# Start-up of the attention phase: first tile handled per batch row, split load semaphores, PE and ACT warm-up work, earlier constant memsets

A Trainium2 kernel in raw Bass, reviewed for correctness before it was run.

## The reference

~~~python
import numpy as np
import jax
import jax.numpy as jnp
def _softmax(x, axis=-1):
    return jax.nn.softmax(x, axis=axis)
def _gelu(x):
    return jax.nn.gelu(x, approximate=True)
def _silu(x):
    return jax.nn.silu(x)
def _sigmoid(x):
    return jax.nn.sigmoid(x)
def _layernorm(x, axis=-1, eps=1e-05):
    m = jnp.mean(x, axis=axis, keepdims=True)
    v = jnp.var(x, axis=axis, keepdims=True)
    return (x - m) / jnp.sqrt(v + eps)
def _scatter_add(tgt, idx, src, axis=0):
    return tgt.at[idx].add(src)
def _segment_sum(src, seg, n):
    return jax.ops.segment_sum(src, seg, n)
kernel_name = 'mk_xattn_ffn_d1_seqx_r4_4fec20'
def setup_inputs(seed: int=0):
    np.random.seed(seed)
    _w = jnp.asarray
    def _rec_inputs():
        import jax
        import jax.numpy as jnp
        _rk = jax.random.key(seed)
        x = 0.002226 + 0.9996 * jax.random.normal(jax.random.fold_in(_rk, 1), (2, 1024, 256), jnp.float32)
        _lenS = 1024 - jax.random.randint(jax.random.fold_in(_rk, 7), (2,), 0, max(1, 1024 // 4) + 1, jnp.int32)
        _lenS2 = 64 - jax.random.randint(jax.random.fold_in(_rk, 8), (2,), 0, max(1, 64 // 4) + 1, jnp.int32)
        _ctx_1024P = jax.random.normal(jax.random.fold_in(_rk, 11), (2, 16, 256), jnp.float32)
        _ctx_1024c = jax.random.dirichlet(jax.random.fold_in(_rk, 511), 0.3 * jnp.ones((16,), jnp.float32), (2, 64))
        _ctx_1024t = jnp.einsum('bsk,bkd->bsd', _ctx_1024c, _ctx_1024P)
        _ctx_1024t = _ctx_1024t * jax.lax.rsqrt(jnp.mean(jnp.square(_ctx_1024t)) + 1e-12) * 0.953939
        ctx_1024 = -7.10856e-05 + 0.999911 * (_ctx_1024t + 0.3 * jax.random.normal(jax.random.fold_in(_rk, 611), (2, 64, 256), jnp.float32))
        _validS = jnp.arange(1024)[None, :] < _lenS[:, None]
        _validS2 = jnp.arange(64)[None, :] < _lenS2[:, None]
        _causal = jnp.tril(jnp.ones((1024, 1024), dtype=bool))
        mask_BxS2_bk0 = jnp.logical_not(jnp.broadcast_to(_validS2[:, :], (2, 64)))
        return (x, ctx_1024, mask_BxS2_bk0)
    x, ctx_1024, mask_BxS2_bk0 = _rec_inputs()
    def _L0_xattn_setup():
        import jax, jax.numpy as jnp
        import numpy as np
        DIM, DIM_HEAD, HEADS, SCALE = (256, 64, 8, 8.0)
        INNER = DIM_HEAD * HEADS
        LN_EPS = 1e-05
        L2_EPS = 1e-12
        def layer_norm(x, w, b):
            mu = jnp.mean(x, axis=-1, keepdims=True)
            var = jnp.mean(jnp.square(x - mu), axis=-1, keepdims=True)
            return (x - mu) * jax.lax.rsqrt(var + LN_EPS) * w + b
        def l2norm(t):
            n = jnp.sqrt(jnp.sum(jnp.square(t), axis=-1, keepdims=True))
            return t / jnp.maximum(n, L2_EPS)
        key = jax.random.key(seed)
        ks = jax.random.split(key, 8)
        b, n, m = (8, 2048, 64)
        x = jax.random.normal(ks[0], (b, n, DIM), dtype=jnp.float32)
        latents = jax.random.normal(ks[1], (b, m, DIM), dtype=jnp.float32)
        mask = jax.random.randint(ks[2], (b, n), 0, 2) > 0
        Wq = jax.random.normal(ks[3], (DIM, INNER), dtype=jnp.float32) * DIM ** (-0.5)
        Wkv = jax.random.normal(ks[4], (DIM, 2 * INNER), dtype=jnp.float32) * DIM ** (-0.5)
        Wo = jax.random.normal(ks[5], (INNER, DIM), dtype=jnp.float32) * INNER ** (-0.5)
        return {'x': x, 'latents': latents, 'mask': mask, 'ln_x_w': jnp.ones((DIM,)), 'ln_x_b': jnp.zeros((DIM,)), 'ln_l_w': jnp.ones((DIM,)), 'ln_l_b': jnp.zeros((DIM,)), 'Wq': Wq, 'Wkv': Wkv, 'q_scale': jnp.ones((DIM_HEAD,)), 'k_scale': jnp.ones((DIM_HEAD,)), 'Wo': Wo, 'ln_o_w': jnp.ones((DIM,)), 'ln_o_b': jnp.zeros((DIM,))}
    _L0_xattn_all = _L0_xattn_setup()
    _L0_xattn_in = {k: v for k, v in _L0_xattn_all.items() if k in ('ln_x_w', 'ln_x_b', 'ln_l_w', 'ln_l_b', 'Wq', 'Wkv', 'q_scale', 'k_scale', 'Wo', 'ln_o_w', 'ln_o_b')}
    del _L0_xattn_all
    def _L0_ffn_setup():
        import jax, jax.numpy as jnp
        import numpy as np
        B, S, D = (4, 1024, 256)
        H = 1024
        RH = 256
        E = 16
        K = 2
        NS = 1
        def _swiglu(x, w1, w2, w3):
            return jax.nn.silu(x @ w1) * (x @ w2) @ w3
        key = jax.random.key(seed)
        ks = jax.random.split(key, 9)
        s = 0.02
        return {'x': jax.random.normal(ks[0], (B, S, D), dtype=jnp.float32), 'router_w': jax.random.normal(ks[1], (D, E), dtype=jnp.float32) * s, 'expert_bias': jnp.zeros((E,), dtype=jnp.float32), 'shared_w1': jax.random.normal(ks[2], (NS, D, H), dtype=jnp.float32) * s, 'shared_w2': jax.random.normal(ks[3], (NS, D, H), dtype=jnp.float32) * s, 'shared_w3': jax.random.normal(ks[4], (NS, H, D), dtype=jnp.float32) * s, 'routed_w1': jax.random.normal(ks[5], (E, D, RH), dtype=jnp.float32) * s, 'routed_w2': jax.random.normal(ks[6], (E, D, RH), dtype=jnp.float32) * s, 'routed_w3': jax.random.normal(ks[7], (E, RH, D), dtype=jnp.float32) * s}
    _L0_ffn_all = _L0_ffn_setup()
    _L0_ffn_in = {k: v for k, v in _L0_ffn_all.items() if k in ('router_w', 'expert_bias', 'shared_w1', 'shared_w2', 'shared_w3', 'routed_w1', 'routed_w2', 'routed_w3')}
    del _L0_ffn_all
    return {'x': x, 'ctx_1024': ctx_1024, 'mask_BxS2_bk0': mask_BxS2_bk0, 'L0_xattn_ln_x_w': _L0_xattn_in['ln_x_w'], 'L0_xattn_ln_x_b': _L0_xattn_in['ln_x_b'], 'L0_xattn_ln_l_w': _L0_xattn_in['ln_l_w'], 'L0_xattn_ln_l_b': _L0_xattn_in['ln_l_b'], 'L0_xattn_Wq': _L0_xattn_in['Wq'], 'L0_xattn_Wkv': _L0_xattn_in['Wkv'], 'L0_xattn_q_scale': _L0_xattn_in['q_scale'], 'L0_xattn_k_scale': _L0_xattn_in['k_scale'], 'L0_xattn_Wo': _L0_xattn_in['Wo'], 'L0_xattn_ln_o_w': _L0_xattn_in['ln_o_w'], 'L0_xattn_ln_o_b': _L0_xattn_in['ln_o_b'], 'L0_ffn_router_w': _L0_ffn_in['router_w'], 'L0_ffn_expert_bias': _L0_ffn_in['expert_bias'], 'L0_ffn_shared_w1': _L0_ffn_in['shared_w1'], 'L0_ffn_shared_w2': _L0_ffn_in['shared_w2'], 'L0_ffn_shared_w3': _L0_ffn_in['shared_w3'], 'L0_ffn_routed_w1': _L0_ffn_in['routed_w1'], 'L0_ffn_routed_w2': _L0_ffn_in['routed_w2'], 'L0_ffn_routed_w3': _L0_ffn_in['routed_w3']}
def reference(x, ctx_1024, mask_BxS2_bk0, L0_xattn_ln_x_w, L0_xattn_ln_x_b, L0_xattn_ln_l_w, L0_xattn_ln_l_b, L0_xattn_Wq, L0_xattn_Wkv, L0_xattn_q_scale, L0_xattn_k_scale, L0_xattn_Wo, L0_xattn_ln_o_w, L0_xattn_ln_o_b, L0_ffn_router_w, L0_ffn_expert_bias, L0_ffn_shared_w1, L0_ffn_shared_w2, L0_ffn_shared_w3, L0_ffn_routed_w1, L0_ffn_routed_w2, L0_ffn_routed_w3):
    import jax
    import jax.numpy as jnp
    def _L0_xattn_ref(x, latents, mask, ln_x_w, ln_x_b, ln_l_w, ln_l_b, Wq, Wkv, q_scale, k_scale, Wo, ln_o_w, ln_o_b):
        import jax, jax.numpy as jnp
        import numpy as np
        DIM, DIM_HEAD, HEADS, SCALE = (256, 64, 8, 8.0)
        INNER = DIM_HEAD * HEADS
        LN_EPS = 1e-05
        L2_EPS = 1e-12
        def layer_norm(x, w, b):
            mu = jnp.mean(x, axis=-1, keepdims=True)
            var = jnp.mean(jnp.square(x - mu), axis=-1, keepdims=True)
            return (x - mu) * jax.lax.rsqrt(var + LN_EPS) * w + b
        def l2norm(t):
            n = jnp.sqrt(jnp.sum(jnp.square(t), axis=-1, keepdims=True))
            return t / jnp.maximum(n, L2_EPS)
        b, n, _ = x.shape
        m = latents.shape[1]
        x = layer_norm(x, ln_x_w, ln_x_b)
        latents = layer_norm(latents, ln_l_w, ln_l_b)
        q = latents @ Wq
        kv_input = jnp.concatenate([x, latents], axis=1)
        kv = kv_input @ Wkv
        k, v = jnp.split(kv, 2, axis=-1)
        def to_heads(t):
            return t.reshape(t.shape[0], t.shape[1], HEADS, DIM_HEAD).transpose(0, 2, 1, 3)
        q, k, v = map(to_heads, (q, k, v))
        q = l2norm(q) * q_scale
        k = l2norm(k) * k_scale
        sim = jnp.einsum('bhid,bhjd->bhij', q, k) * SCALE
        full_mask = jnp.concatenate([mask, jnp.ones((b, m), dtype=bool)], axis=1)[:, None, None, :]
        max_neg = -jnp.finfo(sim.dtype).max
        sim = jnp.where(full_mask, sim, max_neg)
        attn = jax.nn.softmax(sim.astype(jnp.float32), axis=-1).astype(sim.dtype)
        out = jnp.einsum('bhij,bhjd->bhid', attn, v)
        out = out.transpose(0, 2, 1, 3).reshape(b, m, INNER)
        return layer_norm(out @ Wo, ln_o_w, ln_o_b)
    def _L0_ffn_ref(x, router_w, expert_bias, shared_w1, shared_w2, shared_w3, routed_w1, routed_w2, routed_w3):
        import jax, jax.numpy as jnp
        import numpy as np
        B, S, D = (4, 1024, 256)
        H = 1024
        RH = 256
        E = 16
        K = 2
        NS = 1
        def _swiglu(x, w1, w2, w3):
            return jax.nn.silu(x @ w1) * (x @ w2) @ w3
        shared_out = jnp.sum(jax.vmap(lambda w1, w2, w3: _swiglu(x, w1, w2, w3))(shared_w1, shared_w2, shared_w3), axis=0)
        scores = jax.nn.sigmoid(x @ router_w)
        sel_scores = scores + expert_bias
        _, top_idx = jax.lax.top_k(sel_scores, K)
        top_scores = jnp.take_along_axis(scores, top_idx, axis=-1)
        gates = jnp.sum(jax.nn.one_hot(top_idx, E, dtype=scores.dtype) * top_scores[..., None], axis=-2)
        xf = x.reshape(-1, D)
        gf = gates.reshape(-1, E).T
        def body(acc, ws):
            w1, w2, w3, g = ws
            return (acc + _swiglu(xf, w1, w2, w3) * g[:, None], None)
        routed_out, _ = jax.lax.scan(body, jnp.zeros_like(xf), (routed_w1, routed_w2, routed_w3, gf))
        return shared_out + routed_out.reshape(x.shape)
    x = x + _L0_xattn_ref(ctx_1024, _layernorm(x, axis=-1), mask_BxS2_bk0, L0_xattn_ln_x_w, L0_xattn_ln_x_b, L0_xattn_ln_l_w, L0_xattn_ln_l_b, L0_xattn_Wq, L0_xattn_Wkv, L0_xattn_q_scale, L0_xattn_k_scale, L0_xattn_Wo, L0_xattn_ln_o_w, L0_xattn_ln_o_b)
    x = x + _L0_ffn_ref(_layernorm(x, axis=-1), L0_ffn_router_w, L0_ffn_expert_bias, L0_ffn_shared_w1, L0_ffn_shared_w2, L0_ffn_shared_w3, L0_ffn_routed_w1, L0_ffn_routed_w2, L0_ffn_routed_w3)
    return x
_drawn_inputs = setup_inputs
def setup_inputs(seed=0):
    import zlib
    import numpy as np
    out = dict(_drawn_inputs(seed))
    spreads = {'L0_xattn_ln_x_w': (1.0, 0.6),
     'L0_xattn_ln_x_b': (0.0, 0.732),
     'L0_xattn_ln_l_w': (1.0, 0.2),
     'L0_xattn_ln_l_b': (0.0, 0.1),
     'L0_xattn_q_scale': (1.0, 0.2),
     'L0_xattn_k_scale': (1.0, 0.2),
     'L0_xattn_ln_o_w': (1.0, 0.2),
     'L0_xattn_ln_o_b': (0.0, 0.1),
     'L0_ffn_expert_bias': (0.0, 0.731)}
    factors = {'L0_ffn_router_w': 8.0,
     'L0_ffn_routed_w1': 6.155,
     'L0_ffn_routed_w2': 6.117,
     'L0_ffn_routed_w3': 6.101,
     'L0_ffn_shared_w1': 7.347,
     'L0_ffn_shared_w2': 7.323,
     'L0_ffn_shared_w3': 7.319}
    for name, (base, spread) in spreads.items():
        noise = np.random.default_rng([zlib.crc32(name.encode()), seed]).standard_normal(out[name].shape)
        drawn = base * np.exp(spread * noise) if base else spread * noise
        out[name] = jnp.asarray(drawn.astype(out[name].dtype))
    for name, factor in factors.items():
        out[name] = (out[name] * factor).astype(out[name].dtype)
    return out
~~~

## The kernel before

This version passed the check below.

Parts that the change does not touch are left out, as marked.

~~~python
from contextlib import ExitStack
import concourse.bass as bass
from concourse import mybir
F32 = mybir.dt.float32
F32R = mybir.dt.float32r
I32 = mybir.dt.int32
ACT = mybir.ActivationFunctionType
ALU = mybir.AluOpType
AX = mybir.AxisListType
B, S, D = 2, 1024, 256
M = 64
H, DH = 8, 64
INNER = H * DH
P = 128
DK = D // P
TQ = S // P
TK = TQ + 1
NT = B * TQ
BH = B * H
QC = 512
CH = S // QC
SCALE = 8.0
LN_EPS, L2_EPS = 1e-5, 1e-12
MASKED = -1e30
E, HID = 16, 256
SH = 1024
SU = SH // P
GR = 512
RCOL = 32
RT = P // RCOL
RR = TQ // RT
NG = NT * P // GR
TOP = 2
NS = (TOP * NT * P + E * (P - 1)) // P
NGAT = 3
FAR = 99.0
PAIRS = B * H // 2
NCH = PAIRS * CH
BATCH = 3
PHASES = TK // BATCH
RING = 3
SLOTS = CH * TK
PROBS = 2 * BATCH
TURNS = 5
LAST = 3
ADDS = TK - LAST
def wait(eng, sem, value):
    if isinstance(value, int) and value <= 0:
        return
    eng.wait_ge(sem, value)
def build(nc, x, ctx, mask, ln_x_w, ln_x_b, ln_l_w, ln_l_b, wq, wkv, q_scale, k_scale, wo,
          ln_o_w, ln_o_b, router_w, expert_bias, sw1, sw2, sw3, rw1, rw2, rw3, out, dbg=None):
    es = ExitStack()
    def sb(name, shape, dt=F32, stack=es):
        return stack.enter_context(nc.sbuf_tensor(name, shape, dt))
    def sem(name):
        return es.enter_context(nc.semaphore(name))
    xs_dram = nc.dram_tensor("slot_rows", (NS * P, D), F32, kind="Internal").ap()
    ys_dram = nc.dram_tensor("slot_results", (NS * P, D), F32, kind="Internal").ap()
    rec_dram = nc.dram_tensor("row_sum_reciprocals", (2, 2 * QC), F32, kind="Internal").ap()
# ... lines 61 to 100 left out
    if nc.sbuf_bytes_remaining > first_end:
        early.enter_context(nc.sbuf_tensor("rest_of_first", [P, (nc.sbuf_bytes_remaining - first_end) // 4], F32))
# ... lines 103 to 137 left out
    if nc.sbuf_bytes_remaining > att_end:
        ffn.enter_context(nc.sbuf_tensor("rest_of_att", [P, (nc.sbuf_bytes_remaining - att_end) // 4], F32))
# ... lines 140 to 143 left out
    CST_AT = 4 * (TQ + 2 * TK) * B * INNER
    rt.enter_context(nc.sbuf_tensor("below_consts", [P, CST_AT // 4], F32))
    below_bytes = nc.sbuf_bytes_remaining
    wo_sb = sb("wo_sb", [P, INNER // P, D], stack=rt)
    lno = sb("lno", [P, 2, D], stack=rt)
    xres = sb("xres", [P, 2, 2, D], stack=rt)
# ... lines 150 to 167 left out
    tiles_f = sb("tiles_f", [P, E], stack=rt)
    ends = [sb(f"ends{k}", [P, E], stack=rt) for k in range(2)]
    offs = sb("offs", [P, E], stack=rt)
    posf = sb("posf", [P, NT], stack=rt)
    rt_bytes = below_bytes - nc.sbuf_bytes_remaining
    PER_E = 4 * DK * 2 * HID
    OVER_C = (CST_AT - W12_AT) // PER_E
    OVER_R = (CST_AT + cst_bytes - W12_AT) // PER_E
    OVER_END = -(-(CST_AT + rt_bytes - W12_AT) // PER_E)
    rt.close()
    early.close()
    bank = [es.enter_context(nc.psum_tensor(f"bank{i}", [P, 512], F32)) for i in range(8)]
    ident_made, ln_loaded, w_loaded = sem("ident_made"), sem("ln_weights_loaded"), sem("projections_loaded")
    consts_loaded, consts_made, masks_made = sem("consts_loaded"), sem("consts_made"), sem("masks_made")
    xs_zeroed = sem("xs_zeroed")
    x_loaded, var_ready, rs_ready = sem("x_loaded"), sem("var_ready"), sem("rs_ready")
    xnorm_ready, xt_turned, xT_ready = sem("xnorm_ready"), sem("xt_turned"), sem("xT_ready")
    q_made, k_made, v_made = sem("q_made"), sem("k_made"), sem("v_made")
    sq_ready, ssq_ready, nrm_ready = sem("sq_ready"), sem("ssq_ready"), sem("nrm_ready")
    q_used, k_used, v_used = sem("q_used"), sem("k_used"), sem("v_used")
    ring_made, ring_used, hi_ready = sem("ring_made"), sem("ring_used"), sem("hi_ready")
    neg_ready, neg_row = sem("neg_ready"), sem("neg_row")
    scores_made, probs_ready, pv_done = sem("scores_made"), sem("probs_ready"), sem("pv_done")
    summed, tail_ready, o_ready = sem("summed"), sem("tail_ready"), sem("o_ready")
    sum_kept, o_kept, sum_spread = sem("sum_kept"), sem("o_kept"), sem("sum_spread")
    rec_ready, rec_stored, rec_loaded = sem("rec_ready"), sem("rec_stored"), sem("rec_loaded")
    c_loaded, xres_ready, xres_used = sem("c_loaded"), sem("xres_ready"), sem("xres_used")
    xres_loaded = [sem(f"xres_loaded{i}") for i in range(2)]
    y_made, y_used, cvar_ready, crs_ready = sem("y_made"), sem("y_used"), sem("cvar_ready"), sem("crs_ready")
    xf_ready, xf_turned, xf_moved = sem("xf_ready"), sem("xf_turned"), sem("xf_moved")
# ... lines 198 to 211 left out
    NC_CONST = 10
    def inside(s):
        return not isinstance(s, int) or 0 <= s < NS
    def slot_loop(eng, body):
        for c in range(4):
# ... lines 217 to 222 left out
    MASKED_ROUND = CH * TQ
    K_LEFT, Q_LEFT, K_RIGHT, K_CTX, Q_RIGHT = range(TURNS)
    TURN_AT = {0: (K_LEFT, Q_LEFT), 1: (K_RIGHT, K_CTX, Q_RIGHT)}
    ROUNDS = {1: ((), (0,), (1,), (2,)), 2: ((3,), (4,), (5,), (6,)), 3: ((7,), (8,), (9,), (10,)),
              4: ((11,), (12,), (13,), (14,)), 5: ((15,), (16,), (), ())}
    HALF = TQ // CH
    LATE_MASKED = MASKED_ROUND + 1
    LATE_NEG = 2
    FIRST_TURNS = {0: ((0, Q_RIGHT),), 1: ((1, K_LEFT), (1, Q_LEFT)), 2: ((1, K_RIGHT), (1, K_CTX), (1, Q_RIGHT))}
    FIRST_ROUNDS = {0: (((0, 8),), ((0, 9),), ((0, 10),), ((0, 11),)),
# ... lines 233 to 270 left out
    for i in range(PAIRS):
        ring_put("neg", i)
        for f in range(CH * PHASES):
            for turn in phase_turns(i, f):
                ring_put("turn", *turn)
            for a, place in enumerate(phase_rounds(i, f)):
                if i == 0 and f == LATE_NEG and a == 1:
                    ring_put("late_neg", 0)
                for j, r in place:
                    ring_rounds(j, (r,))
            if f == PHASES:
                ring_put("sum", 2 * i)
            if f == 0 and i:
                ring_put("sum", 2 * i - 1)
    ring_put("sum", NCH - 1)
    def ring_freed(n):
        return sum(key[0] != "sum" for key in ring_order[:n])
    def ring_kept(n):
        return sum(key[0] == "sum" for key in ring_order[:max(n, 0)])
    def ring_bank(u):
        return bank[4 + u % RING]
    O_BANK = 7
    X_BANK = 0
    QKV_BANK = ((2, 3, 7), (1, 6))
    CTX_BANK = ((None, 3, 7), (None, 2, 0))
    LATE_BANKS = (1, 7, 0)
    def late_bank(t):
        return bank[LATE_BANKS[t % len(LATE_BANKS)]]
    def qk_bank(n, c, i):
        return bank[(QKV_BANK if n < NT else CTX_BANK)[c][i]]
    def xT_of(n, c):
        if n < NT and c == 1:
            t = n // B
            return acc[:, t // 4, t // 2 % 2, t % 2 * D:(t % 2 + 1) * D].rearrange("p (k n) -> p k n", k=DK)
        return xT[:, c, :, :]
    def sq_of(c, i):
        return (sq, tail)[c][:, i, :]
    def late_count(t):
        return TQ + B + t + 1
    LOW, HIGH = slice(0, DH), slice(DH, P)
    GB = NG - 1
    FIRST = 2
    EARLY = FIRST
    COUNT_AT = TQ - FIRST + 4
    def beside(n):
        t = FIRST + n
        return t if n >= 0 and t < TQ else None
    def y_bank(t):
        if t < EARLY:
            return ring_bank(ring_at[("sum", NCH - 3 + t)])
        return bank[2] if t == EARLY else bank[6]
    def turn_bank(t):
        return y_bank(t) if t < EARLY else bank[7]
    block = es.enter_context(nc.Block())
    @block.sync
    def _(sp):
        c = consts_loaded
        def load_x(t, kind):
            wait(sp, xnorm_ready, t)
            for b in range(B):
                if kind == "latent":
                    sp.dma_start(xin[:, b, :], x[b, bass.ds(t * P, P), :]).then_inc(x_loaded, 16)
                else:
                    for r in range(P // M):
                        sp.dma_start(xin[r * M:(r + 1) * M, b, :], ctx[b, :, :]).then_inc(x_loaded, 16)
        load_x(0, "latent")
        for k in range(DK):
            sp.dma_start(wqkv[:, k, 0:INNER], wq[k * P:(k + 1) * P, :]).then_inc(w_loaded, 16)
            sp.dma_start(wqkv[:, k, INNER:], wkv[k * P:(k + 1) * P, :]).then_inc(w_loaded, 16)
        for r in range(2):
            sp.dma_start(qks[r * DH:(r + 1) * DH, 0:1], q_scale.rearrange("(p a) -> p a", a=1)).then_inc(c, 16)
            sp.dma_start(qks[r * DH:(r + 1) * DH, 1:2], k_scale.rearrange("(p a) -> p a", a=1)).then_inc(c, 16)
        for b in range(B):
            sp.dma_start(mask_i[:, b:b + 1], mask[b, :].rearrange("(m a) -> m a", a=1)).then_inc(c, 16)
        for r in (0, DH):
            sp.dma_start(maskrow_i[r:r + 1, :, :], mask.rearrange("(a b) m -> a b m", a=1)).then_inc(c, 16)
        sp.dma_start(ebias[:, :], expert_bias.rearrange("(a d) -> a d", a=1).to_broadcast([P, E])).then_inc(c, 16)
        sp.dma_start(wr[:, :, 0:E], router_w.rearrange("(k p) e -> p k e", p=P)).then_inc(c, 16)
        with sp.Fori(1, TQ) as t:
            load_x(t, "latent")
        load_x(TQ, "context")
        sp.wait_ge(masks_made, 1)
        for s in range(NS):
            sp.dma_start(xs_dram[s * P:(s + 1) * P, :], zrow[:, :]).then_inc(xs_zeroed, 16)
        for w, src in enumerate((sw1, sw2)):
            sp.dma_start(w12s[:, :, w, :], src[0].rearrange("(k p) h -> p k h", p=P)).then_inc(w12s_loaded, 16)
# ... lines 357 to 419 left out
        for s in range(3):
            sp.dma_start(xsl[:, s, :], xs_dram[s * P:(s + 1) * P, :]).then_inc(slot_loaded[s], 16)
        slot_loop(sp, slot)
        for n in range(NT):
            sp.wait_ge(combined, n + 1)
            if n == 4 * GB:
                sp.wait_ge(ysh_added, NG)
            sp.dma_start(out[n % B, (n // B) * P:(n // B + 1) * P, :], x2[:, n, :]).then_inc(out_stored, 16)
        sp.wait_ge(out_stored, 16 * NT)
    @block.gpsimd
    def _(pool):
        g = nc.gpsimd
        g.memset(half[:, :, :], -0.5)
        g.memset(eps[:, :, :], LN_EPS)
        g.memset(ident[:, :], 0.0)
        g.memset(wr[:, :, E:], 0.0)
        g.drain()
        g.affine_select(out=ident[:, :], in_=ident[:, :], compare_op=ALU.not_equal, fill=1.0,
                        base=0, pattern=[[-1, P]], channel_multiplier=1)
        g.drain().then_inc(ident_made, 1)
        def deviations(made, count, ready, twice=False):
            pool.wait_ge(made, count)
            if twice:
                g.tensor_scalar(sd[:, :, :], mv[:, :, 1:2], 1.0 + LN_EPS, LN_EPS * LN_EPS, ALU.mult, ALU.add)
            else:
                g.tensor_tensor(sd[:, :, :], mv[:, :, 1:2], eps[:, :, :], ALU.add)
            g.drain()
            g.tensor_tensor(rs[:, :, :], sd[:, :, :], half[:, :, :], ALU.pow).then_inc(ready, 1)
        deviations(var_ready, 1, rs_ready, True)
        g.memset(firstrow[:, :].bitcast(F32), 0.0)
        for buf, value in ((maskf, MASKED), (zrow, 0.0), (own_tile, 0.0), (zero, 0.0)):
            g.memset(buf[:, :], value)
        g.memset(zneg[:, :, :], 0.0)
        g.memset(ones_r[:, :].bitcast(F32), 1.0)
        g.memset(maskrow[:, :, :].bitcast(F32), 0.0)
        g.drain()
        def stage_a(t):
            deviations(var_ready, t + 2, rs_ready, not (isinstance(t, int) and t == TQ - 1))
        stage_a(0)
        pool.wait_ge(consts_loaded, 16 * NC_CONST)
        g.tensor_scalar(maskf[0:M, :], mask_i[:, :], -1.0, -MASKED, ALU.add, ALU.mult)
        for r in (0, DH):
            g.drain()
            g.tensor_scalar(maskrow[r:r + 1, :, :], maskrow_i[r:r + 1, :, :], -1.0, -MASKED, ALU.add, ALU.mult)
            g.drain()
            g.memset(firstrow[r:r + 1, :].bitcast(F32), 1.0)
            g.drain()
        g.tensor_scalar(qks[:, 0:1], qks[:, 0:1], SCALE, None, ALU.mult)
        for r in (0, DH):
            g.affine_select(out=own_tile[:, :], in_=own_tile[:, :], compare_op=ALU.not_equal, fill=1.0,
                            base=-r, pattern=[[-1, TQ]], channel_multiplier=1)
            g.drain()
# ... lines 472 to 474 left out
        def add_bias(t):
            pool.wait_ge(xres_loaded[t % 2], 32 * (t // 2 + 1))
            g.tensor_tensor(xres[:, t % 2, :, :], xres[:, t % 2, :, :], lno[:, 1, :].unsqueeze(1).to_broadcast([P, 2, D]),
                            ALU.add).then_inc(xres_ready, 1)
        def deviations_c(t):
            for i in range(2):
                deviations(cvar_ready, 2 * t + i + 1, crs_ready)
            if t + 2 < TQ:
                add_bias(t + 2)
        for m in range(NCH):
            if m == NCH - 1:
                pool.wait_ge(c_loaded, 48)
                add_bias(0)
                add_bias(1)
            n = TK * m
            if m >= 2:
                pool.wait_ge(ring_made, ring_at[("sum", m - 2)] + 1)
            pool.wait_ge(probs_ready, 2 * (n + 2))
            g.tensor_tensor(acc[:, m % 2, :, :], prob[:, n % PROBS, :, :], prob[:, (n + 1) % PROBS, :, :],
                            ALU.add).then_inc(summed, 1)
            for kt in range(2, ADDS):
                pool.wait_ge(probs_ready, 2 * (n + kt + 1))
                pool.wait_ge(summed, ADDS * m + kt - 1)
                g.tensor_tensor(acc[:, m % 2, :, :], acc[:, m % 2, :, :], prob[:, (n + kt) % PROBS, :, :],
                                ALU.add).then_inc(summed, 1)
            if m == NCH - 1:
                deviations_c(0)
            pool.wait_ge(tail_ready, m + 1)
            pool.wait_ge(summed, ADDS * (m + 1) - 1)
            g.tensor_tensor(acc[:, m % 2, :, :], acc[:, m % 2, :, :], tail[:, :, :], ALU.add).then_inc(summed, 1)
        deviations_c(1)
        pool.wait_ge(o_ready, NCH)
        g.memset(upper[:, :], 1.0)
        g.memset(allones[:, :], 1.0)
        g.iota(number_i[:, :], pattern=[[1, E]], base=-int(FAR), channel_multiplier=0)
        g.iota(slot_i[:, :], pattern=[[1, NS + 1]], base=0, channel_multiplier=0)
        g.drain()
# ... lines 512 to 516 left out
        for t in range(2, TQ):
            deviations_c(t)
        pool.wait_ge(placed, 1)
        pool.wait_ge(xs_zeroed, 16 * NS)
        for n in range(NT):
            for k in range(TOP):
                g.indirect_dma_start(out=xs_dram, out_offset=bass.IndirectOffsetOnAxis(ap=posi[:, n, k:k + 1], axis=0),
                                     in_=xf[:, n, :], in_offset=None).then_inc(scattered, 16)
        for p in range(2):
            pool.wait_ge(yo_stored[p], 16 * ((NS + 1 - p) // 2))
        for n in range(NT):
            wait(pool, combined, n - NGAT + 1)
            for k in range(TOP):
                g.indirect_dma_start(out=gat[n % NGAT][:, k, :], out_offset=None, in_=ys_dram,
                                     in_offset=bass.IndirectOffsetOnAxis(ap=posi[:, n, k:k + 1], axis=0)
                                     ).then_inc(gathered[n % NGAT], 16)
    @block.tensor
    def _(pe):
        mm_ = nc.tensor.matmul
        pe.wait_ge(ident_made, 1)
        def turn_x(t):
            pe.wait_ge(xnorm_ready, t + 1)
            for c in range(B):
                for k in range(DK):
                    last = nc.tensor.transpose(bank[X_BANK][:, c * D + k * P:c * D + (k + 1) * P],
                                               xn2[:, c, k * P:(k + 1) * P], ident[:, :])
                last.then_inc(xt_turned, 1)
        def project(dst, n, c, j):
            pe.wait_ge(xT_ready, n + 1)
            for k in range(DK):
                last = mm_(dst[:, :], xT_of(n, c)[:, k, :], wqkv[:, k, j * INNER:(j + 1) * INNER],
                           start=(k == 0), stop=(k == DK - 1))
            last.then_inc((q_made, k_made, v_made)[j], 1)
        def project_tile(n, c, j):
            wait(pe, *((q_used, n - 1), (k_used, n - 1), (v_used, n // B))[j])
            project(bank[QKV_BANK[c][j]], n, c, j)
        def project_late(t):
            if t:
                pe.wait_ge(v_used, late_count(t) - len(LATE_BANKS))
            else:
                pe.wait_ge(q_used, NT)
            project(late_bank(t), B * t + 1, 1, 2)
        turn_x(0)
        pe.wait_ge(w_loaded, 16 * 2 * DK)
        for t in range(TQ):
            for j in range(3):
                project_tile(2 * t, 0, j)
            project_tile(2 * t + 1, 1, 0)
            turn_x(t + 1)
            project_tile(2 * t + 1, 1, 1)
        pe.wait_ge(masks_made, 1)
        def ring_slot(*key):
            u = ring_at[key]
            if u >= RING:
                wait(pe, ring_used, ring_freed(u + 1 - RING))
                wait(pe, sum_kept, ring_kept(u + 1 - RING))
            return ring_bank(u)
        def turn_heads(i, g):
            b, j = divmod(i, PAIRS // B)
            cols = slice(j * P, (j + 1) * P)
            if g == K_CTX and b == 1 and j == 0:
                pe.wait_ge(k_used, NT + B)
            src, first, n = {K_LEFT: (kn, 0, 4), K_RIGHT: (kn, 4, 4), K_CTX: (kn, TQ, 1),
                             Q_LEFT: (on, 0, 4), Q_RIGHT: (on, 4, 4)}[g]
            dst = ring_slot("turn", i, g)
            for a in range(n):
                last = nc.tensor.transpose(dst[:, a * P:(a + 1) * P], src[:, first + a, b, cols], ident[:, :])
            last.then_inc(ring_made, 1)
        def piece_round(i, r):
            p, b = i % 2, i // (PAIRS // B)
            two = [ring_slot("piece", i, r, h) for h in range(2)]
            if masked_tiles(i, r) is None:
# ... lines 589 to 591 left out
                if r == 1:
                    pe.wait_ge(ring_used, ring_freed(ring_at[("turn", i, K_RIGHT)] + 1))
                if t == TQ // 2 and c == 0:
                    pe.wait_ge(ring_used, ring_freed(ring_at[("turn", i, Q_RIGHT)] + 1))
                for h, rows in enumerate((LOW, HIGH)):
                    mm_(two[h][:, :], q_hi[p][rows, t * P:(t + 1) * P], k_hi[p][rows, c * QC:(c + 1) * QC],
                        start=True, stop=True).then_inc(ring_made, 1)
            else:
                t0, t1 = masked_tiles(i, r)
                pe.wait_ge(ring_used, ring_freed(ring_at[("turn", i, K_CTX if t1 <= TQ // 2 else Q_RIGHT)] + 1))
                for h, rows in enumerate((LOW, HIGH)):
                    mm_(two[h][:, 0:(t1 - t0) * M].rearrange("p (t m) -> p t m", m=M), firstrow[rows, :],
# ... lines 604 to 611 left out
        def turn_neg(i):
            dst = ring_slot("neg", i)
            pe.wait_ge(neg_ready, i + 2 if i else 1)
            nc.tensor.transpose(dst[:, 0:P], zneg[:, :, :].rearrange("p a d -> p (a d)"), ident[:, :])\
                .then_inc(ring_made, 1)
# ... lines 617 to 621 left out
        def score_slot(i, s):
# ... lines 623 to 642 left out
            if s == TK:
                pe.wait_ge(ring_used, ring_freed(ring_at[("neg", i) if i else ("late_neg", 0)] + 1))
            for h, rows in enumerate((LOW, HIGH)):
                mm_(two[h][:, :], ones_r[rows, :], neg_max[rows, queries], start=False, stop=True)\
# ... lines 647 to 776 left out
        def count_tokens():
# ... lines 778 to 780 left out
            mm_(bank[6][:, 0:E], upper[:, :], taken[:, :], start=True, stop=True)
            mm_(bank[7][:, 0:E], allones[:, :], taken[:, :], start=True, stop=True).then_inc(counts_made, 1)
        def hidden(g, u):
            n = SU * g + u
# ... lines 785 to 790 left out
        def down(g, u, beside_pair=None):
# ... lines 792 to 794 left out
            if g == 0 and u in (0, 2):
                pe.wait_ge(w3s_loaded, 16 if u == 0 else 32)
            if u == 0:
                wait(pe, ysh_added, g)
# ... lines 799 to 830 left out
        def turn_slot(s, i, c):
            pe.wait_ge(slot_loaded[c % 4], 16 * (i + c // 4 + 1))
            for k in range(DK):
                last = nc.tensor.transpose(bank[c % 2][:, k * P:(k + 1) * P], xsl[:, c % 4, k * P:(k + 1) * P],
                                           ident[:, :])
            last.then_inc(slot_turned, 1)
        def slot_hidden(s, p):
# ... lines 838 to 845 left out
        def slot_down(s, p):
            e = nc.tensor.value_load(exps[0:1, bass.ds(s, 1)], min_val=0, max_val=E - 1)
            pe.wait_ge(rg_ready, s + 1)
            wait(pe, yo_ready, s - 1)
# ... lines 850 to 859 left out
                slot_down(s - 1, (c + 1) % 2)
        turn_slot(0, 0, 0)
        slot_loop(pe, slot)
        for g in range(GB, NG):
            shared(g)
    @block.scalar
    def _(act):
        a = nc.scalar.activation
        for kind, vecs in enumerate(((ln_l_w, ln_l_b), (ln_x_w, ln_x_b))):
            for i, vec in enumerate(vecs):
                for k in range(DK):
                    act.dma_start(lnw[:, kind, i, k:k + 1],
                                  vec[k * P:(k + 1) * P].rearrange("(p a) -> p a", a=1)).then_inc(ln_loaded, 16)
        def affine(n, c, kind):
            act.wait_ge(xt_turned, n + B - c)
            if c == 0:
                wait(act, v_made, n // B)
            for k in range(DK):
                last = a(xT_of(n, c)[:, k, :], bank[X_BANK][:, c * D + k * P:c * D + (k + 1) * P], ACT.Identity,
                         scale=lnw[:, kind, 0, k:k + 1], bias=lnw[:, kind, 1, k:k + 1])
            last.then_inc(xT_ready, 1)
        def square(n, c, i):
            wait(act, ssq_ready, n - 1)
            act.wait_ge((q_made, k_made)[i], n + 1)
            a(sq_of(c, i), qk_bank(n, c, i)[:, :], ACT.Square).then_inc(sq_ready, 1)
        def keep_v(t, c, src, count):
            act.wait_ge(v_made, count)
            a(vn[:, t, c, :], src[:, :], ACT.Copy).then_inc(v_used, 1)
        def keep_late(t):
            keep_v(t, 1, late_bank(t), late_count(t))
        def lengths(n):
            act.wait_ge(ssq_ready, n + 1)
            a(nrm[:, :], ssq[:, :], ACT.Sqrt).then_inc(nrm_ready, 1)
        act.wait_ge(ln_loaded, 16 * 4 * DK)
        for c in range(B):
            affine(c, c, 0)
        for t in range(TQ):
            if t:
                lengths(2 * t - 1)
            square(2 * t, 0, 0)
            square(2 * t, 0, 1)
            keep_v(t, 0, bank[QKV_BANK[0][2]], t + 1)
            lengths(2 * t)
            square(2 * t + 1, 1, 0)
            for c in range(B):
                affine(2 * t + 2 + c, c, 1 if t == TQ - 1 else 0)
            square(2 * t + 1, 1, 1)
        act.wait_ge(masks_made, 1)
        def round_heads(i, g):
            p = i % 2
            u = ring_at[("turn", i, g)]
            act.wait_ge(ring_made, u + 1)
            if g in (Q_LEFT, Q_RIGHT):
                cols = turn_cols(g)
                last = a(q_hi[p][:, cols], ring_bank(u)[:, :], ACT.Copy, scale=qks[:, 0:1])
            else:
                cols = turn_cols(g)
                last = a(k_hi[p][:, cols], ring_bank(u)[:, 0:cols.stop - cols.start], ACT.Copy, scale=qks[:, 1:2])
            last.then_inc(hi_ready, 1)
        def exponentials(i, s):
            n = SLOTS * i + s
            kt = s % TK
            old = n - PROBS
            wait(act, pv_done, old + 1)
            if old >= 0:
                m, k = divmod(old, TK)
                if k < ADDS:
                    act.wait_ge(summed, ADDS * m + max(k, 1))
                else:
                    act.wait_ge(tail_ready, m + 1)
            bias = maskf[:, i // (PAIRS // B):i // (PAIRS // B) + 1] if kt == TK - 1 else zero[:, :]
            for h in range(2):
                act.wait_ge(scores_made, 2 * n + h + 1)
                a(prob[:, n % PROBS, h, :], bank[2 * (n % 2) + h][:, :], ACT.Exp, bias=bias).then_inc(probs_ready, 1)
        def keep_sum(m):
            u = ring_at[("sum", m)]
            act.wait_ge(ring_made, u + 1)
            wait(act, o_ready, m - 1)
            a(rec[:, m % 2, :], ring_bank(u)[:, :], ACT.Copy).then_inc(sum_kept, 1)
        def keep_o(m):
            act.wait_ge(pv_done, TK * (m + 1))
            a(o_raw[:, m % 2, :], bank[O_BANK][:, :], ACT.Copy).then_inc(o_kept, 1)
        round_heads(0, K_LEFT)
# ... lines 943 to 972 left out
        def copy_xfT(t):
            act.wait_ge(xf_turned, t + 1)
            src = turn_bank(t)[:, :].rearrange("p (c k n) -> p k c n", c=B, k=DK)
            dst = xfT[:, :, 2 * t * P:(2 * t + 2) * P].rearrange("p k (c n) -> p k c n", c=B)
            a(dst, src, ACT.Copy).then_inc(xf_moved, 1)
        def copy_logits():
            act.wait_ge(logits_made, 1)
            a(logits[:, :, :], bank[6][:, :].rearrange("p (r n) -> p r n", r=RR), ACT.Copy).then_inc(logits_ready, 1)
        def make_scores():
            act.wait_ge(logits_turned, 1)
            for r in range(RR):
                src = bank[7][:, B * r * P:B * (r + 1) * P].rearrange("p (c i e) -> p i c e", c=B, e=RCOL)
# ... lines 985 to 989 left out
        def shared(g):
            for u in range(SU):
                n = SU * g + u
                last = beside(n - 2)
                if last == TQ - 1:
                    copy_logits()
                    make_scores()
                act.wait_ge(hid_made, n + 1)
                wait(act, hid_ready, n - 1)
                a(sil[:, u % 2, :], bank[2 * (u % 2)][:, :], ACT.Silu).then_inc(sil_ready, 1)
                if beside(n - 1) is not None:
# ... lines 1001 to 1003 left out
        def copy_slotT(s, p):
            act.wait_ge(slot_turned, s + 1)
            a(xsT[:, p, :, :], bank[p][:, 0:D].rearrange("p (k n) -> p k n", k=DK), ACT.Copy).then_inc(slotT_ready, 1)
        def slot_silu(s, p):
            act.wait_ge(rh_made, s + 1)
            wait(act, rg_ready, s - 1)
            a(sil[:, p, 0:HID], bank[2 + p][:, 0:HID], ACT.Silu).then_inc(rsil_ready, 1)
        def copy_result(s, p, before):
            act.wait_ge(ry_made, s + 1)
            wait(act, yo_stored[p], 16 * before)
            a(yo[:, p, :], bank[6 + p][:, 0:D], ACT.Copy).then_inc(yo_ready, 1)
        def slot(s, i, c):
# ... lines 1016 to 1021 left out
        copy_slotT(0, 0)
        slot_loop(act, slot)
        for g in range(GB, NG):
            shared(g)
    @block.vector
    def _(dve):
        v = nc.vector
        def variances(src, ready):
            for c in range(B):
                v.bn_stats(st[:, c, :], src(c))
            v.drain()
            for c in range(B):
                last = v.bn_aggr(mv[:, c, :], st[:, c, :])
            last.then_inc(ready, 1)
            v.drain()
        def normalise(dst, src, done):
            for c in range(B):
                last = v.tensor_scalar(dst(c), src(c), mv[:, c, 0:1], rs[:, c, :], ALU.subtract, ALU.mult)
            last.then_inc(done, 1)
        def sum_squares(n, c, latent, sq_at):
            for j, i in enumerate((0, 1) if latent else (1,)):
                dve.wait_ge(sq_ready, sq_at + j + 1)
                last = v.tensor_reduce(ssq[:, i * H:(i + 1) * H], sq_of(c, i).rearrange("p (h d) -> p h d", d=DH),
                                       AX.X, ALU.add)
            last.then_inc(ssq_ready, 1)
        def divide_qk(t, n, c, latent):
            dve.wait_ge(nrm_ready, n + 1)
            v.tensor_scalar(rnr[:, :], nrm[:, :], L2_EPS, None, ALU.max)
            v.drain()
            v.reciprocal(rnr[:, :], rnr[:, :])
            v.drain()
            for i, used, dst in ((0, q_used, on), (1, k_used, kn)) if latent else ((1, k_used, kn),):
                rows = dst[:, t, c, :].rearrange("p (h d) -> p h d", d=DH)
                v.tensor_tensor(rows, qk_bank(n, c, i)[:, :].rearrange("p (h d) -> p h d", d=DH),
                                rnr[:, i * H:(i + 1) * H].unsqueeze(2).to_broadcast([P, H, DH]),
                                ALU.mult).then_inc(used, 1)
        xin_, xn2_ = (lambda c: xin[:, c, :]), (lambda c: xn2[:, c, :])
        dve.wait_ge(x_loaded, 32)
        variances(xin_, var_ready)
        dve.wait_ge(rs_ready, 1)
        normalise(xn2_, xin_, xnorm_ready)
        for t in range(TQ):
            dve.wait_ge(x_loaded, 32 * (t + 2) + (32 if t == TQ - 1 else 0))
            variances(xin_, var_ready)
            if t:
                sum_squares(2 * t - 1, 1, True, 2 * (2 * t - 1))
            dve.wait_ge(rs_ready, t + 2)
            dve.wait_ge(xt_turned, 2 * t + 2)
            normalise(xn2_, xin_, xnorm_ready)
            if t:
                divide_qk(t - 1, 2 * t - 1, 1, True)
            sum_squares(2 * t, 0, True, 2 * (2 * t))
            divide_qk(t, 2 * t, 0, True)
        dve.wait_ge(masks_made, 1)
        def split_heads(i, g):
            p = i % 2
            u = ring_at[("turn", i, g)]
            dve.wait_ge(hi_ready, TURNS * i + g + 1)
            if g in (Q_LEFT, Q_RIGHT):
                cols = turn_cols(g)
                hi, lo, scale = q_hi[p], q_lo[p], qks[:, 0:1]
            else:
                cols = turn_cols(g)
                hi, lo, scale = k_hi[p], k_lo[p], qks[:, 1:2]
            v.scalar_tensor_tensor(lo[:, cols], ring_bank(u)[:, 0:cols.stop - cols.start], scale, hi[:, cols],
                                   ALU.mult, ALU.subtract).then_inc(ring_used, 1)
        def reduce_round(i, r):
            for h in range(2):
                u = ring_at[("piece", i, r, h)]
                dve.wait_ge(ring_made, u + 1)
                if masked_tiles(i, r) is None:
                    t, c = divmod(r, CH)
                    v.tensor_reduce(mx[:, h, t, c:c + 1], ring_bank(u)[:, :], AX.X, ALU.max).then_inc(ring_used, 1)
                else:
                    t0, t1 = masked_tiles(i, r)
                    v.tensor_reduce(mx[:, h, t0:t1, CH], ring_bank(u)[:, 0:(t1 - t0) * M]
                                    .rearrange("p (t m) -> p t m", m=M), AX.X, ALU.max).then_inc(ring_used, 1)
        def negate(i, t0=0, t1=TQ):
# ... lines 1100 to 1102 left out
            if i:
                dve.wait_ge(ring_made, ring_at[("neg", i - 1) if i > 1 else ("late_neg", 0)] + 1)
            v.tensor_scalar(zneg[:, :, t0:t1], mm[:, :, t0:t1], -1.0, None, ALU.mult).then_inc(neg_ready, 1)
        def spread_neg(u, z, done):
            n = TQ // CH
            v.tensor_tensor(neg_max[:, z * QC:(z + 1) * QC].rearrange("p (t c) -> p t c", c=P),
                            ring_bank(u)[:, 0:P].unsqueeze(1).to_broadcast([P, n, P]),
                            own_tile[:, z * n:(z + 1) * n].unsqueeze(2).to_broadcast([P, n, P]),
                            ALU.mult).then_inc(done, 1)
        def keep_neg(i):
            u = ring_at[("neg", i)]
# ... lines 1114 to 1124 left out
        def add_tail(m):
# ... lines 1126 to 1130 left out
            dve.wait_ge(probs_ready, 2 * (n + LAST))
            v.tensor_tensor(tail[:, :, :], tail[:, :, :], prob[:, (n + 2) % PROBS, :, :], ALU.add).then_inc(tail_ready, 1)
        def divide(m):
            i, c = divmod(m, CH)
# ... lines 1135 to 1146 left out
            v.tensor_tensor(on[:, 4 * c:4 * c + 4, b, j * P:(j + 1) * P], o.rearrange("p (t q) -> p t q", q=P),
                            rec[:, m % 2, :].rearrange("p (t q) -> p t q", q=P), ALU.mult).then_inc(o_ready, 1)
        def invert_sums(m):
            dve.wait_ge(sum_spread, 32 * (m + 1))
# ... lines 1151 to 1202 left out
        def product(g, u):
            n = SU * g + u
            dve.wait_ge(sil_ready, n + 1)
            v.tensor_tensor(gsh[:, u % 2, :], sil[:, u % 2, :], bank[2 * (u % 2) + 1][:, :], ALU.mult).then_inc(hid_ready, 1)
        def add_shared(g):
            dve.wait_ge(ysh_made, g + 1)
# ... lines 1209 to 1274 left out
        v.drain()
        v.tensor_reduce(taken[:, :], work[0][:, :, :].rearrange("p n e -> p e n"), AX.X, ALU.add).then_inc(taken_ready, 1)
        v.memset(work[1][:, 0:1, :], 0.0)
        v.tensor_copy(work[1][:, 1:NT, :], work[0][:, 0:NT - 1, :])
# ... lines 1279 to 1344 left out
        def slot_product(s, p):
            dve.wait_ge(rsil_ready, s + 1)
            wait(dve, ry_made, s - 1)
            v.tensor_tensor(rgT[:, p, :], sil[:, p, 0:HID], bank[2 + p][:, HID:], ALU.mult).then_inc(rg_ready, 1)
        def slot(s, i, c):
            if inside(s):
# ... lines 1351 to 1378 left out
_INS = ["x", "ctx_1024", "mask_BxS2_bk0", "L0_xattn_ln_x_w", "L0_xattn_ln_x_b", "L0_xattn_ln_l_w",
# ... lines 1380 to 1383 left out
def kernel(**inputs):
# ... lines 1385 to 1389 left out
    for name in _INS:
# ... lines 1391 to 1394 left out
        args.append(nc.dram_tensor(f"in_{name}", a.shape, mybir.dt.from_np(a.dtype), kind="ExternalInput").ap())
    out = nc.dram_tensor("out", (B, S, D), F32, kind="ExternalOutput").ap()
# ... lines 1397 to 1400 left out
~~~

## The change

The change shortens the time before the first projection. The first x tile is loaded, measured, normalised, transposed and scaled one batch row at a time on its own semaphores. The second row gets a separate PSUM bank, so ScalarE can read one row while TensorE turns the other. Weight and norm-vector loads are counted separately so that each consumer waits only for what it needs, and GpSimd does its constant memsets before the first statistics arrive. Throw-away transposes are meant to keep the PE clock up, and a dummy square root brings in the ACT table early.

~~~diff
--- before.py
+++ after.py
@@ -176,13 +176,18 @@
     OVER_END = -(-(CST_AT + rt_bytes - W12_AT) // PER_E)
     rt.close()
     early.close()
     bank = [es.enter_context(nc.psum_tensor(f"bank{i}", [P, 512], F32)) for i in range(8)]
-    ident_made, ln_loaded, w_loaded = sem("ident_made"), sem("ln_weights_loaded"), sem("projections_loaded")
+    ident_made, small_made = sem("ident_made"), sem("small_constants_made")
+    ln_loaded = [sem("latent_norm_loaded"), sem("context_norm_loaded")]
+    wq_loaded, wkv_loaded = sem("query_weights_loaded"), sem("key_value_weights_loaded")
     consts_loaded, consts_made, masks_made = sem("consts_loaded"), sem("consts_made"), sem("masks_made")
     xs_zeroed = sem("xs_zeroed")
     x_loaded, var_ready, rs_ready = sem("x_loaded"), sem("var_ready"), sem("rs_ready")
+    first_loaded = [sem(f"first_tile_loaded{c}") for c in range(B)]
+    first_var, first_rs = sem("first_var_ready"), sem("first_rs_ready")
     xnorm_ready, xt_turned, xT_ready = sem("xnorm_ready"), sem("xt_turned"), sem("xT_ready")
+    first_norm = sem("first_norm_ready")
     q_made, k_made, v_made = sem("q_made"), sem("k_made"), sem("v_made")
     sq_ready, ssq_ready, nrm_ready = sem("sq_ready"), sem("ssq_ready"), sem("nrm_ready")
     q_used, k_used, v_used = sem("q_used"), sem("k_used"), sem("v_used")
     ring_made, ring_used, hi_ready = sem("ring_made"), sem("ring_used"), sem("hi_ready")
@@ -289,9 +294,12 @@
         return sum(key[0] == "sum" for key in ring_order[:max(n, 0)])
     def ring_bank(u):
         return bank[4 + u % RING]
     O_BANK = 7
+    WARM_BEFORE, WARM_BEHIND = 10, 3
     X_BANK = 0
+    def x_bank(n):
+        return bank[5] if n == 1 else bank[X_BANK]
     QKV_BANK = ((2, 3, 7), (1, 6))
     CTX_BANK = ((None, 3, 7), (None, 2, 0))
     LATE_BANKS = (1, 7, 0)
     def late_bank(t):
@@ -332,12 +340,14 @@
                     sp.dma_start(xin[:, b, :], x[b, bass.ds(t * P, P), :]).then_inc(x_loaded, 16)
                 else:
                     for r in range(P // M):
                         sp.dma_start(xin[r * M:(r + 1) * M, b, :], ctx[b, :, :]).then_inc(x_loaded, 16)
-        load_x(0, "latent")
+        for b in range(B):
+            sp.dma_start(xin[:, b, :], x[b, 0:P, :]).then_inc(first_loaded[b], 16)
         for k in range(DK):
-            sp.dma_start(wqkv[:, k, 0:INNER], wq[k * P:(k + 1) * P, :]).then_inc(w_loaded, 16)
-            sp.dma_start(wqkv[:, k, INNER:], wkv[k * P:(k + 1) * P, :]).then_inc(w_loaded, 16)
+            sp.dma_start(wqkv[:, k, 0:INNER], wq[k * P:(k + 1) * P, :]).then_inc(wq_loaded, 16)
+        for k in range(DK):
+            sp.dma_start(wqkv[:, k, INNER:], wkv[k * P:(k + 1) * P, :]).then_inc(wkv_loaded, 16)
         for r in range(2):
             sp.dma_start(qks[r * DH:(r + 1) * DH, 0:1], q_scale.rearrange("(p a) -> p a", a=1)).then_inc(c, 16)
             sp.dma_start(qks[r * DH:(r + 1) * DH, 1:2], k_scale.rearrange("(p a) -> p a", a=1)).then_inc(c, 16)
         for b in range(B):
@@ -428,34 +438,38 @@
         sp.wait_ge(out_stored, 16 * NT)
     @block.gpsimd
     def _(pool):
         g = nc.gpsimd
+        g.memset(eps[:, :, :], LN_EPS)
         g.memset(half[:, :, :], -0.5)
-        g.memset(eps[:, :, :], LN_EPS)
         g.memset(ident[:, :], 0.0)
         g.memset(wr[:, :, E:], 0.0)
-        g.drain()
+        g.drain().then_inc(small_made, 1)
         g.affine_select(out=ident[:, :], in_=ident[:, :], compare_op=ALU.not_equal, fill=1.0,
                         base=0, pattern=[[-1, P]], channel_multiplier=1)
         g.drain().then_inc(ident_made, 1)
+        g.memset(firstrow[:, :].bitcast(F32), 0.0)
+        for buf, value in ((maskf, MASKED), (zrow, 0.0), (own_tile, 0.0), (zero, 0.0)):
+            g.memset(buf[:, :], value)
+        g.memset(zneg[:, :, :], 0.0)
+        g.memset(ones_r[:, :].bitcast(F32), 1.0)
+        g.memset(maskrow[:, :, :].bitcast(F32), 0.0)
+        g.drain()
         def deviations(made, count, ready, twice=False):
             pool.wait_ge(made, count)
             if twice:
                 g.tensor_scalar(sd[:, :, :], mv[:, :, 1:2], 1.0 + LN_EPS, LN_EPS * LN_EPS, ALU.mult, ALU.add)
             else:
                 g.tensor_tensor(sd[:, :, :], mv[:, :, 1:2], eps[:, :, :], ALU.add)
             g.drain()
             g.tensor_tensor(rs[:, :, :], sd[:, :, :], half[:, :, :], ALU.pow).then_inc(ready, 1)
-        deviations(var_ready, 1, rs_ready, True)
-        g.memset(firstrow[:, :].bitcast(F32), 0.0)
-        for buf, value in ((maskf, MASKED), (zrow, 0.0), (own_tile, 0.0), (zero, 0.0)):
-            g.memset(buf[:, :], value)
-        g.memset(zneg[:, :, :], 0.0)
-        g.memset(ones_r[:, :].bitcast(F32), 1.0)
-        g.memset(maskrow[:, :, :].bitcast(F32), 0.0)
-        g.drain()
+        for c in range(B):
+            pool.wait_ge(first_var, c + 1)
+            g.tensor_scalar(sd[:, c, :], mv[:, c, 1:2], 1.0 + LN_EPS, LN_EPS * LN_EPS, ALU.mult, ALU.add)
+            g.drain()
+            g.tensor_tensor(rs[:, c, :], sd[:, c, :], half[:, c, :], ALU.pow).then_inc(first_rs, 1)
         def stage_a(t):
-            deviations(var_ready, t + 2, rs_ready, not (isinstance(t, int) and t == TQ - 1))
+            deviations(var_ready, t + 1, rs_ready, not (isinstance(t, int) and t == TQ - 1))
         stage_a(0)
         pool.wait_ge(consts_loaded, 16 * NC_CONST)
         g.tensor_scalar(maskf[0:M, :], mask_i[:, :], -1.0, -MASKED, ALU.add, ALU.mult)
         for r in (0, DH):
@@ -533,13 +547,20 @@
     @block.tensor
     def _(pe):
         mm_ = nc.tensor.matmul
         pe.wait_ge(ident_made, 1)
+        def keep_warm(n):
+            for _ in range(n):
+                nc.tensor.transpose(ring_bank(0)[:, 0:P], ident[:, :], ident[:, :])
+        keep_warm(WARM_BEFORE)
         def turn_x(t):
-            pe.wait_ge(xnorm_ready, t + 1)
+            if t:
+                pe.wait_ge(xnorm_ready, t + 1)
             for c in range(B):
+                if t == 0:
+                    pe.wait_ge((first_norm, xnorm_ready)[c], 1)
                 for k in range(DK):
-                    last = nc.tensor.transpose(bank[X_BANK][:, c * D + k * P:c * D + (k + 1) * P],
+                    last = nc.tensor.transpose(x_bank(B * t + c)[:, c * D + k * P:c * D + (k + 1) * P],
                                                xn2[:, c, k * P:(k + 1) * P], ident[:, :])
                 last.then_inc(xt_turned, 1)
         def project(dst, n, c, j):
             pe.wait_ge(xT_ready, n + 1)
@@ -556,11 +577,14 @@
             else:
                 pe.wait_ge(q_used, NT)
             project(late_bank(t), B * t + 1, 1, 2)
         turn_x(0)
-        pe.wait_ge(w_loaded, 16 * 2 * DK)
+        keep_warm(WARM_BEHIND)
+        pe.wait_ge(wq_loaded, 16 * DK)
         for t in range(TQ):
             for j in range(3):
+                if t == 0 and j == 1:
+                    pe.wait_ge(wkv_loaded, 16 * DK)
                 project_tile(2 * t, 0, j)
             project_tile(2 * t + 1, 1, 0)
             turn_x(t + 1)
             project_tile(2 * t + 1, 1, 1)
@@ -868,15 +892,17 @@
         for kind, vecs in enumerate(((ln_l_w, ln_l_b), (ln_x_w, ln_x_b))):
             for i, vec in enumerate(vecs):
                 for k in range(DK):
                     act.dma_start(lnw[:, kind, i, k:k + 1],
-                                  vec[k * P:(k + 1) * P].rearrange("(p a) -> p a", a=1)).then_inc(ln_loaded, 16)
+                                  vec[k * P:(k + 1) * P].rearrange("(p a) -> p a", a=1)).then_inc(ln_loaded[kind], 16)
+        act.wait_ge(small_made, 1)
+        a(nrm[:, 0:2], eps[:, :, 0], ACT.Sqrt)
         def affine(n, c, kind):
-            act.wait_ge(xt_turned, n + B - c)
+            act.wait_ge(xt_turned, n + 1 if n < B else n + B - c)
             if c == 0:
                 wait(act, v_made, n // B)
             for k in range(DK):
-                last = a(xT_of(n, c)[:, k, :], bank[X_BANK][:, c * D + k * P:c * D + (k + 1) * P], ACT.Identity,
+                last = a(xT_of(n, c)[:, k, :], x_bank(n)[:, c * D + k * P:c * D + (k + 1) * P], ACT.Identity,
                          scale=lnw[:, kind, 0, k:k + 1], bias=lnw[:, kind, 1, k:k + 1])
             last.then_inc(xT_ready, 1)
         def square(n, c, i):
             wait(act, ssq_ready, n - 1)
@@ -889,9 +915,9 @@
             keep_v(t, 1, late_bank(t), late_count(t))
         def lengths(n):
             act.wait_ge(ssq_ready, n + 1)
             a(nrm[:, :], ssq[:, :], ACT.Sqrt).then_inc(nrm_ready, 1)
-        act.wait_ge(ln_loaded, 16 * 4 * DK)
+        act.wait_ge(ln_loaded[0], 16 * 2 * DK)
         for c in range(B):
             affine(c, c, 0)
         for t in range(TQ):
             if t:
@@ -900,8 +926,10 @@
             square(2 * t, 0, 1)
             keep_v(t, 0, bank[QKV_BANK[0][2]], t + 1)
             lengths(2 * t)
             square(2 * t + 1, 1, 0)
+            if t == TQ - 1:
+                act.wait_ge(ln_loaded[1], 16 * 2 * DK)
             for c in range(B):
                 affine(2 * t + 2 + c, c, 1 if t == TQ - 1 else 0)
             square(2 * t + 1, 1, 1)
         act.wait_ge(masks_made, 1)
@@ -1055,18 +1083,24 @@
                 v.tensor_tensor(rows, qk_bank(n, c, i)[:, :].rearrange("p (h d) -> p h d", d=DH),
                                 rnr[:, i * H:(i + 1) * H].unsqueeze(2).to_broadcast([P, H, DH]),
                                 ALU.mult).then_inc(used, 1)
         xin_, xn2_ = (lambda c: xin[:, c, :]), (lambda c: xn2[:, c, :])
-        dve.wait_ge(x_loaded, 32)
-        variances(xin_, var_ready)
-        dve.wait_ge(rs_ready, 1)
-        normalise(xn2_, xin_, xnorm_ready)
+        for c in range(B):
+            dve.wait_ge(first_loaded[c], 16)
+            v.bn_stats(st[:, c, :], xin[:, c, :])
+            v.drain()
+            v.bn_aggr(mv[:, c, :], st[:, c, :]).then_inc(first_var, 1)
+        v.drain()
+        for c in range(B):
+            dve.wait_ge(first_rs, c + 1)
+            v.tensor_scalar(xn2[:, c, :], xin[:, c, :], mv[:, c, 0:1], rs[:, c, :], ALU.subtract, ALU.mult)\
+                .then_inc((first_norm, xnorm_ready)[c], 1)
         for t in range(TQ):
-            dve.wait_ge(x_loaded, 32 * (t + 2) + (32 if t == TQ - 1 else 0))
+            dve.wait_ge(x_loaded, 32 * (t + 1) + (32 if t == TQ - 1 else 0))
             variances(xin_, var_ready)
             if t:
                 sum_squares(2 * t - 1, 1, True, 2 * (2 * t - 1))
-            dve.wait_ge(rs_ready, t + 2)
+            dve.wait_ge(rs_ready, t + 1)
             dve.wait_ge(xt_turned, 2 * t + 2)
             normalise(xn2_, xin_, xnorm_ready)
             if t:
                 divide_qk(t - 1, 2 * t - 1, 1, True)
~~~

## The check

The check is the build for the chip, then a run in the instruction-level simulator with its race detector on. The run must end, and the outputs must be finite and agree with the reference within bounds. The ways it can end:

A. it passes
B. a data race: two accesses to the same memory (SBUF, PSUM or DRAM) that nothing orders, a PSUM bank conflict among them
C. a semaphore race: a wait that different increments can meet, or an increment or clear that is not ordered with a wait and can change what the wait sees
D. deadlock or hang: instructions wait on each other for ever, whether the build finds the cycle, the simulator stops, or the run times out
E. NaN or inf turns up in an output or on the way
F. wrong values: finite, but they differ from the reference by more than the check allows
G. a read of memory that was never written or still holds another tile's data, or an access out of bounds
H. the build refuses the kernel: no space, an operand or instruction that the hardware rules do not allow, or a check of the builder such as low-precision accumulation
I. the chip stops the program with an error

## The review, before the run

**Renumbered counters.** Tile 0 no longer touches `x_loaded`, `var_ready` or `rs_ready`.
- `load_x(1..7)` gives 32 each and the context gives 64, so the total is 7·32 + 64 = 288.
- DVE trip t waits `32 * (t + 1)`, plus 32 at t = 7. The last wait is 256 + 32 = 288, and trip 0 waits 32, which is tile 1.
- `var_ready` gets one increment per trip. `stage_a(t)` waits t+1 and DVE waits `rs_ready` t+1, so both agree.
- `xnorm_ready` still gets exactly one for tile 0, from c = 1. The SP wait `xnorm_ready, t` and the PE wait `t + 1` therefore keep their meaning.

**First tile chain.**
- Each `first_loaded[b]` has one DMA of 16 and is waited at 16.
- DVE issues both `bn_aggr` (`first_var` 1, 2) before waiting on `first_rs`. Pool waits 1 then 2, so there is no cycle.
- PE waits `first_norm` for row 0 and `xnorm_ready` for row 1.
- `xin` is reloaded only after row 1 is normalised, which follows row 0 on DVE. The old code relied on the same engine order, incrementing only on `last`.

**sd, rs, mv reuse.** `stage_a(0)` rewrites `sd` and `rs` after `var_ready` 1. DVE raises that only after waiting `first_rs` 2 and finishing both normalisations. The tile-1 rewrite of `mv` also follows those waits. The lost memset-and-drain gap between the two Pool stages is thus covered by semaphores. Pool keeps its drain between writing `sd` and the `pow`.

**PSUM banks.**
- Row 1 of tile 0 goes to `bank[5]` through `x_bank(1)`, used by both the PE transpose and the ACT `affine`.
- `affine` waits `n + 1` for n < 2, so ACT reads bank 0 while PE may write bank 5. These are different banks.
- Later tiles keep `n + B - c` = 2t+4 for both rows, since they share bank 0.
- `turn_x(1)` overwrites bank 0 after `project_tile(1, 1, 0)`, whose `xT_ready` 2 proves both affines done.
- Banks 4 and 5 appear in none of `QKV_BANK`, `CTX_BANK` or `LATE_BANKS`. Their next use is the ring, after all of this.

**Warm-up transposes.** They read `ident` after `ident_made` and write `bank[4][:, 0:128]`, which nobody reads. PE itself writes that bank next, in order, so no stale bytes or open accumulation remain. The output is fp32, like the existing transposes.

**xn2.** DVE rewrites it after `xt_turned` 2t+2 = 2, that is, after both rows are turned. PE's read of row 0 and DVE's write of row 1 are disjoint.

**Weights and norm vectors.**
- `wq_loaded` and `wkv_loaded` get two DMAs each and are waited at 32. The wkv wait stands before j = 1 of the first trip.
- `ln_loaded[kind]` gets four DMAs each, 64 = `16 * 2 * DK`.
- Kind 1 is first used at t = 7, just behind its own wait.

**Dummy Sqrt.** `eps[:, :, 0]` and `nrm[:, 0:2]` are both [128, 2]. `small_made` is raised by a drain after the `eps` memset. `lengths(0)` rewrites all of `nrm` later on ACT. It waits on `ssq_ready`, which comes through `sq_ready` increments that ACT issues after the dummy. DVE reads `nrm` only after `nrm_ready`.

**Moved memsets.** They fill the same buffers and are still drained before the mask code uses them. The constants they precede arrive in other buffers (`mask_i`, `maskrow_i`).

**Numerics.** The double layer norm formula is the same, applied per row. `sd[:, c, :]`, `mv[:, c, 1:2]` and `half[:, c, :]` are all [128, 1].

**Build.** Eight more semaphores are requested against the 256 on the core, of which some are reserved. The printed code has no leftover use of `w_loaded` or of a scalar `ln_loaded`.

**Least trust.** The `nrm` dummy write and the per-row handover lean on in-order completion within one engine, and omitted lines could still use an old name or count. The old version used the same ordering assumption and passed.

A 0.92, B 0.03, C 0.01, D 0.01, E 0.005, F 0.01, G 0.005, H 0.01, I 0.00

Forecast: A

## The result

The version passed the check. It also gave the right result on a Trainium2 chip.

## Which parts matter

Each of these was run through the same check:

- the change without its part at lines 440 to 457 (from `def deviations(made, count, ready, twice=False):`) of the kernel before: deadlocked ("DeadlockException: Deadlock detected! / simulate(): machine quiescent with 33 timeline(s) still parked — deadlock: /   core 0 I-1207: parked on DeviceAcquire { device: Engine { engine: PE, component: WAIT_STAGE }, role: OTHER, parts: DeviceParts { mask: 65535, mode: 0 } }")

## Why

The change holds because each wait it renumbers has an increment to match. Each buffer it splits is also ordered by row.

**The Pool and DVE handover for tile 0.** This is the only part a run tested separately. With lines 440 to 457 of the kernel before put back, the check deadlocked. Laid out in code order, that version shows the hang.
- DVE issues both `bn_aggr` with `first_var`, then stops at `dve.wait_ge(first_rs, c + 1)`. Its first `variances(xin_, var_ready)` stands after that wait.
- Pool, in the old text, first runs `deviations(var_ready, 1, rs_ready, True)`. It waits for `var_ready` 1, and no instruction in it raises `first_rs`.
- So DVE waits for an increment that nothing issues, and Pool waits for one that stands behind DVE's wait.
- PE is a plausible further victim: after its warm-up it waits for `first_norm`, which DVE raises after `first_rs`. The message names a parked PE but not its semaphore, so the exact instruction is not settled.

In the full version, the loop with `pool.wait_ge(first_var, c + 1)` raises `first_rs` twice. `stage_a(t)` then waits for `t + 1`. DVE raises `var_ready` 1 only after both `first_rs` waits and both normalisations, so the rewrite of `sd`, `rs` and `mv` cannot overtake the tile-0 uses. Leaving `stage_a` at `t + 2` would put Pool one increment ahead of DVE, and the two would wait for each other (not run).

**The x loads.** Tile 0 no longer counts in `x_loaded`. Tiles 1 to 7 give 7·32 = 224 and the context gives 64, so the total is 288. The last wait is 32·8 + 32 = 288. The old `t + 2` would ask for 320, which never comes (not run).

**The transpose bank.** `affine` now waits for `n + 1` when n < 2, so ScalarE may read row 0 while TensorE turns row 1. That is safe because `x_bank(1)` is bank 5 while row 0 is in bank 0, and both the transpose and the `affine` go through `x_bank`. Keeping row 1 in bank 0 with the earlier wait would allow an ACT read and a PE write on one bank at once. The Trainium skill's page "PSUM — Partial Sum Buffer" says such an overlap raises a collision even at disjoint columns (not run).

The next turn into bank 0 follows `project_tile(2 * t + 1, 1, 0)`. That waits for `xT_ready` 2 in the first trip, which shows both `affine` reads have ended. The next use of bank 5 is in the ring of banks 4 to 6, which PE issues after those waits.

**Weights and norm vectors.** `wq_loaded` and `wkv_loaded` receive two DMAs each and are waited for at 32. The second wait stands before `j == 1`, the first use of the key columns. Each `ln_loaded[kind]` receives four DMAs, 64 in all. The wait for kind 1 stands at `t == TQ - 1`, just before the first `affine` of that kind.

**The extra work.** The warm-up transposes read `ident` after `ident_made` and write bank 4, which no engine reads before PE writes it again. The early square root reads `eps` after `small_made`. Its two columns of `nrm` are rewritten by `lengths(0)`, which stands behind `sq_ready` increments ScalarE issues after the early square root.

**Not settled.** No part other than the Pool one was removed on its own. The evidence therefore does not show which of the other waits are strictly needed. Nothing shown gives a time, so the intended gain is not confirmed.

## On a chip

A simulator pass leaves timing open; the chip run settled only that the result is right, and no times are shown. The Trainium skill's page "TensorE: Matmul & The Clock Gate" reports that transpose-mode work does not engage the full PE clock as matmuls do, so whether `keep_warm` helps is unknown.

## The review in hindsight

The forecast was right. The step that decided it was the renumbering: 7·32 + 64 = 288 against the final wait of 288, and `stage_a(t)` against DVE's `rs_ready` at `t + 1`. The statement "Pool waits 1 then 2, so there is no cycle" rests on Pool raising `first_rs` before it waits for `var_ready`. The run with the Pool part put back shows that the start-up needs Pool's `first_rs` increments; that text raises none, so the run does not test the order of the two waits by itself.

The places of least trust were the `nrm` dummy write, the per-row handover's reliance on same-engine order, and old names or counts in omitted lines. None of them made the check fail. The one run with a part removed hung on the cross-engine handover of tile 0, which the review had checked under its first tile chain.

## What to carry to other kernels

When the first trip of a pipeline is moved onto its own semaphores, renumber, on every engine, the waits on each semaphore that this trip no longer increments, and recompute the last trip's total against the number of increments. Check that each new semaphore has a producer, and that the producer does not first wait for an increment that stands behind the new wait: here, restoring only the Pool side left `first_rs` with no increment, and the kernel deadlocked. If a reader is released earlier while the writer continues, give the two separate PSUM banks, since accesses to disjoint columns of one bank can still collide.
